# A change to a kernel

A Trainium2 kernel in raw Bass. Each change is traced through the code before it is run; then its result is given, and at the end why.

## The inputs

The reference program's inputs, by name, type and shape:

~~~text
x: float32 [16, 100, 512]
ctx_2048: float32 [16, 361, 512]
mask_BxS2_ik0: int32 [16, 361]
L0_xattn_ln1_w: float32 [512]
L0_xattn_ln1_b: float32 [512]
L0_xattn_ln2_w: float32 [512]
L0_xattn_ln2_b: float32 [512]
L0_xattn_maa_x: float32 [512]
L0_xattn_maa_w: float32 [512]
L0_xattn_maa_k: float32 [512]
L0_xattn_maa_v: float32 [512]
L0_xattn_maa_r: float32 [512]
L0_xattn_maa_g: float32 [512]
L0_xattn_maa_w1: float32 [512, 160]
L0_xattn_maa_w2: float32 [5, 32, 512]
L0_xattn_time_decay: float32 [512]
L0_xattn_decay_w1: float32 [512, 64]
L0_xattn_decay_w2: float32 [64, 512]
L0_xattn_faaaa: float32 [32, 16, 1]
L0_xattn_Wr: float32 [512, 512]
L0_xattn_Wk: float32 [512, 512]
L0_xattn_Wv: float32 [512, 512]
L0_xattn_Wg: float32 [512, 512]
L0_xattn_Wo: float32 [512, 512]
L0_xattn_gn_w: float32 [512]
L0_xattn_gn_b: float32 [512]
L0_xattn_fmaa_k: float32 [512]
L0_xattn_fmaa_r: float32 [512]
L0_xattn_fWk: float32 [512, 512]
L0_xattn_fWr: float32 [512, 512]
L0_xattn_fWv: float32 [512, 512]
L1_xattn_q_w: float32 [512, 512]
L1_xattn_q_b: float32 [512]
L1_xattn_kv_w: float32 [512, 1024]
L1_xattn_kv_b: float32 [1024]
L1_xattn_out_w: float32 [512, 512]
L1_xattn_out_b: float32 [512]
L1_xattn_postnorm_w: float32 [512]
L1_xattn_mlp_w1: float32 [512, 2048]
L1_xattn_mlp_b1: float32 [2048]
L1_xattn_mlp_w2: float32 [2048, 512]
L1_xattn_mlp_b2: float32 [512]
~~~

## The kernel

This version passes the check below. Parts that the changes do not touch are left out, as marked.

~~~python
from contextlib import ExitStack
import numpy as np
import concourse.bass as bass
from concourse import mybir
F32 = mybir.dt.float32
F32R = mybir.dt.float32r
I32 = mybir.dt.int32
ALU = mybir.AluOpType
ACT = mybir.ActivationFunctionType
P = 128
SEQS, LEN, C = 16, 100, 512
CTX = 361
CT = C // P
GROUPS = 4
GB = SEQS // GROUPS
GT = GB * LEN
TOK = SEQS * LEN
RH, RS = 32, 16
HPT = P // RS
MIX, MIXR = 5, 32
DECR = 64
AH, AD = 16, 32
KEYS = CTX + LEN
KT_N = 4
KT_W = 116
KPAD = KT_N * KT_W
FF = 4 * C
FT = FF // P
# ... lines 29 to 36 stand in the diff
MEM_AT = 16512
MEM_WORDS = 53200
STEPS = SEQS * CT
O_AT = KT_N * LEN
W_CHUNKS = 4
EARLY_W = 3
VECS = ["ln1_w", "ln1_b", "ln2_w", "ln2_b", "maa_x", "maa_w", "maa_k", "maa_v", "maa_r", "maa_g",
        "time_decay", "faaaa", "gn_w", "gn_b", "fmaa_k", "fmaa_r", "q_b", "k_b", "out_b",
        "postnorm_w", "mlp_b2"]
NVEC = len(VECS) * CT + FT
def spread(ap, axis, n):
    a = ap.unsqueeze(axis)
    return a.broadcast_to(list(a.shape[:axis]) + [n] + list(a.shape[axis + 1:]))
class Signal:
    def __init__(self, nc, ctx, name, per=1):
        self.sem, self.per = ctx.enter_context(nc.semaphore(name)), per
    def at(self, turn, k=None):
        k = self.per if k is None else k
        return turn * self.per + k
class Memory:
    def __init__(self, nc):
        self.nc, self.word = nc, 0
    def at(self, word):
        self.word = word
    def lay(self, name, shape, dt=F32):
# ... lines 62 to 65 left out
        return t[tuple(slice(None) for _ in shape)]
# ... lines 67 to 72 left out
class Results:
# ... lines 74 to 78 left out
    def bank(self, key):
        return self.banks[self.order[key] % len(self.banks)]
    def claim(self, eng, turn, key):
        i, n = self.order[key], len(self.banks)
        if i >= n:
            signal, k = self.readers[i - n]
            eng.wait_ge(signal.sem, signal.at(turn, k))
        else:
            signal, _ = self.readers[i::n][-1]
            eng.wait_ge(signal.sem, signal.at(turn, 0))
# ... lines 89 to 91 left out
    def take(self, eng, turn, key):
        i, n = self.order[key], len(self.banks)
        full = self.full[i % n]
        eng.wait_ge(full.sem, full.at(turn, i // n + 1))
        return self.banks[i % n]
def rwkv_perceiver(nc, xT, ctxT, mask, edgeT, s0T, vecs, v_row, w_mix1, w_mix2, w_dec1, w_dec2, w_kvrg,
                   w_off, w_q, w_kv, w_out, w_mlp1, w_mlp2, heads, heads_sum, heads_back, out):
    with ExitStack() as ctx:
        mem = Memory(nc)
        sb = mem.lay
        vec = sb("vec", [P, NVEC])
        heads_sb = sb("heads_sb", [P, 6 * P + 2 * P - HPT])
        ident = heads_sb[:, 0:P]
        block_ones = heads_sb[:, P:2 * P]
        pick = heads_sb[:, 2 * P:6 * P].rearrange("p (i n) -> p i n", i=4)
        window = heads_sb[:, 6 * P:]
# ... lines 108 to 127 left out
        ext = sb("ext", [P, CT, GB, LEN + 1])
        edge_sb = sb("edge_sb", [P, CT, GB])
# ... lines 130 to 145 left out
        ext3 = sb("ext3", [P, CT, GB, LEN + 1])
        edge3 = sb("edge3", [P, CT, GB])
        shift3 = tile_ct("shift3")
        half_2_at = mem.word
        xr_s, xk_s, kk_s = (mem.split(n, [P, CT, GT]) for n in ("xr", "xk", "kk"))
        rr = tile_ct("rr")
        q_out = tile_ct("q_out")
        w_off_s = [mem.split(f"w_{n}", [P, CT, C]) for n in ("o", "fr", "fk", "fv")] + [mem.split("w_q", [P, CT, C])]
        mem.at(phase_at)
        rec_in = [sb(f"rec_in{ct}", [P, 4, GT]) for ct in range(CT)]
# ... lines 156 to 165 stand in the diff
        mask_i = [sb(f"mask_i{p}", [P, CTX], I32) for p in range(2)]
        row_min, row_sum, row_inv = (sb(n, [P, 2, 4]) for n in ("row_min", "row_sum", "row_inv"))
        assert mem.word <= half_1_at
        mem.at(half_1_at)
        w_k, w_v = (mem.split(n, [P, CT, C]) for n in ("w_kk", "w_vv"))
        h_raw = tile_ct("h_raw", KPAD)
# ... lines 172 to 177 left out
        q_sb = [tile_ct(f"q_sb{p}", LEN) for p in range(2)]
        mask_r = [sb(f"mask_r{p}", [P, KPAD], F32R) for p in range(2)]
        ones_r = sb("ones_r", [P, LEN], F32R)
        v_bias = sb("v_bias", [P, C])
        probs = [sb(f"probs{n}", [P, KPAD]) for n in range(8)]
        pT = [sb(f"pT{a}", [P, KT_N, LEN]) for a in range(4)]
        inv_b = sb("inv_b", [P, 4, AD])
        inv_T = sb("inv_T", [P, LEN])
        o_T = [tile_ct(f"o_T{p}", LEN) for p in range(2)]
# ... lines 187 to 212 left out
        ps_all = ctx.enter_context(nc.psum_tensor("ps_all", [P, 8, 512], F32))
        bank = [ps_all[:, i, :] for i in range(8)]
        ps_v = ps_all[:, 0:4, 0:GT]
        def vcol(name, ct):
            i = VECS.index(name) * CT + ct
            return vec[:, i:i + 1]
        def bias1(m):
            return vec[:, len(VECS) * CT + m:len(VECS) * CT + m + 1]
        def by_seq(ap):
            return ap.rearrange("p (b l) -> p b l", b=GB)
        def group_cols(dram, g):
            return dram[:, :, bass.ds(g * GT, GT)].rearrange("c p n -> p c n")
        def sig(name, per=1):
            return Signal(nc, ctx, name, per)
# ... lines 227 to 229 left out
        for phase, number in (("kvrg", 4), ("off", 5), ("kv", 4), ("mlp", 2 * W_CHUNKS)):
            for n in range(number):
                weights_due[phase, n] = 16 + sum(16 for other, m in weights_due if m == n)
        def await_weights(eng, phase, n):
            eng.wait_ge(weights_in[n].sem, weights_due[phase, n])
# ... lines 235 to 254 left out
        k_ready, v_ready, r_ready, w_ready, g_ready = (sig(f"{n}_ready", CT) for n in "kvrwg")
        rec_stored = sig("rec_stored")
        readers = {"rank4": (mix_rank, 1), "rank1": (mix_rank, 2)}
        readers |= {("mix", j, ct): (mix_scaled, n * CT + ct + 1) for n, j in enumerate(MIX_ORDER) for ct in range(CT)}
        readers |= {("k", ct): (k_ready, ct + 1) for ct in range(CT)} | {("v", ct): (v_ready, ct + 1) for ct in range(CT)}
        readers |= {"dec1": (dec_rank, 1)} | {("r", ct): (r_ready, ct + 1) for ct in range(CT)}
# ... lines 261 to 276 stand in the diff
        yg_in = sig("yg_in")
        x3_in = sig("x3_in")
        y_centred = sig("y_centred", CT)
        y_square = sig("y_square", CT)
        y_std = sig("y_std")
        y_rstd = sig("y_rstd")
# ... lines 283 to 308 left out
        r1 = Results(nc, ctx, "r1_", bank[0:3], readers)
        readers = {(n, ct): (done, ct + 1) for n, done in (("fr", rr_ready), ("fk", relu_ready), ("fv", ff_ready), ("q", q_ready))
                   for ct in range(CT)}
        r2 = Results(nc, ctx, "r2_", bank[3:7], readers)
# ... lines 313 to 362 left out
        def _(sp):
# ... lines 364 to 378 left out
            def load_tile(g, ct):
                sp.dma_start(rec_in[ct], rec_mid[:, ct, :, bass.ds(g * GT, GT)].rearrange("k p n -> p k n")).then_inc(tile_in[ct].sem, 16)
                sp.dma_start(s0_in[ct], s0T[bass.ds(g, 1), :, ct].rearrange("o p q i b -> (o p) q i b")).then_inc(tile_in[ct].sem, 16)
# ... lines 382 to 388 left out
            for n, src in enumerate([w_off[m] for m in range(4)] + [w_q]):
                sp.dma_start(w_off_s[n][2], rows(src)).then_inc(weights_in[n].sem, 16)
            def rec_io(g, last):
                for ct in range(CT):
                    sp.wait_ge(y_ready.sem, y_ready.at(g, ct + 1))
# ... lines 394 to 457 left out
            def store_o(s):
                sp.wait_ge(o_done.sem, CT * (s + 1))
                sp.dma_start(o_mid[:, :, s * LEN:(s + 1) * LEN].rearrange("c p n -> p c n"), o_T[s % 2]).then_inc(o_stored[s % 2].sem, 16)
# ... lines 461 to 504 left out
        def _(pe):
            mm = nc.tensor.matmul
            pe.wait_ge(consts_set.sem, consts_set.per)
# ... lines 508 to 527 left out
            def projections(g, first, last_group):
                pe.wait_ge(mixx_ready.sem, mixx_ready.at(g))
                for key, lo, hi in (("rank4", 0, P), ("rank1", P, MIX * MIXR)):
                    ps = ra.claim(pe, g, key)
                    for kt in range(CT):
                        last = mm(ps[0:hi - lo, 0:GT], mix1[:, kt, lo:hi], scratch[:, kt, :], start=kt == 0, stop=kt == CT - 1)
                    ra.filled(last, key)
                if first:
                    pe.wait_ge(mix2_lo.sem, mix2_lo.per)
                pe.wait_ge(mix_t_lo.sem, mix_t_lo.at(g))
                for j in MIX_ORDER:
                    rows_j = slice(MIXR * (j % 4), MIXR * (j % 4) + MIXR)
                    w, t = (mix2a_s, mix_t4_s) if j < 4 else (mix2b_s, mix_t1_s)
                    for ct in range(CT):
                        ps = ra.claim(pe, g, ("mix", j, ct))
                        cols = slice(ct * P, (ct + 1) * P)
                        ra.filled(exact(ps[:, 0:GT], (w[0][rows_j, cols], w[1][rows_j, cols]), (t[0][rows_j, :], t[1][rows_j, :]), True, True),
                                  ("mix", j, ct))
                for n, name in enumerate("kvrg"):
                    if first:
                        pe.wait_ge(kvrg_lo.sem, n + 1)
                    pe.wait_ge(mixed_lo.sem, mixed_lo.at(g, n + 1))
                    if n == 2:
                        pe.wait_ge(mixed_ready.sem, mixed_ready.at(g))
                        ps = ra.claim(pe, g, "dec1")
                        for kt in range(CT):
                            last = mm(ps[0:DECR, 0:GT], dec1[:, kt, :], mixed_w[:, kt, :], start=kt == 0, stop=kt == CT - 1)
# ... lines 555 to 557 left out
                    if n == 3:
                        pe.wait_ge(dec_rank.sem, dec_rank.at(g))
                        for ct in range(CT):
                            ps = ra.claim(pe, g, ("dec2", ct))
                            ra.filled(mm(ps[:, 0:GT], dec2[:, ct * P:(ct + 1) * P], dec_t, start=True, stop=True), ("dec2", ct))
# ... lines 563 to 565 left out
                        mean_1(g + 1)
            mean_1(0)
            var_1(0)
            pe.wait_ge(loaded.sem, ALL_LOADED)
            projections(0, True, False)
            with pe.Fori(1, GROUPS - 1) as g:
                projections(g, False, False)
# ... lines 573 to 612 stand in the diff
                for ct in cts:
                    ps = r1.claim(pe, g, ("ymean", ct))
                    r1.filled(mm(ps[:, 0:GT], block_ones, y_s[2][:, ct, :], start=True, stop=True), ("ymean", ct))
            def y_var(g):
                ps = r1.claim(pe, g, "yvar")
                for ct in range(CT):
                    pe.wait_ge(y_square.sem, y_square.at(g, ct + 1))
                    last = mm(ps[0:RH, 0:GT], heads_sum_sb[:, ct, :], squares[:, ct, :], start=ct == 0, stop=ct == CT - 1)
                r1.filled(last, "yvar")
            def y_back(g):
                pe.wait_ge(y_rstd.sem, y_rstd.at(g))
                for ct in range(CT):
                    ps = r1.claim(pe, g, ("yback", ct))
                    r1.filled(mm(ps[:, 0:GT], heads_back_sb[:, ct, :], rstd[0:RH, :], start=True, stop=True), ("yback", ct))
            def y_project(g):
                pe.wait_ge(y_lo_set.sem, y_lo_set.at(g))
                for ct in range(CT):
                    project(r1, g, ("o", ct), w_off_s[0], ct, y_s)
            def mean_2(g):
                pe.wait_ge(x2_ready.sem, x2_ready.at(g))
                ps = r1.claim(pe, g, "mean2")
                for kt in range(CT):
                    last = mm(ps[:, 0:GT], mean_ones, x2[:, kt, :], start=kt == 0, stop=kt == CT - 1)
                r1.filled(last, "mean2")
            def var_2(g):
                pe.wait_ge(square3.sem, square3.at(g))
                ps = r1.claim(pe, g, "var2")
                for kt in range(CT):
                    last = mm(ps[:, 0:GT], mean_ones, squares[:, kt, :], start=kt == 0, stop=kt == CT - 1)
                r1.filled(last, "var2")
            def channel_mixing(g, n):
                if n is not None:
                    y_mean(n, (0, 1, 2))
                if g is not None:
                    pe.wait_ge(xrk_lo.sem, xrk_lo.at(g, CT))
                    for ct in range(CT):
                        project(r2, g, ("fr", ct), w_off_s[1], ct, xr_s)
# ... lines 650 to 681 left out
            pe.wait_ge(off_lo.sem, off_lo.per)
# ... lines 683 to 686 left out
            pe.wait_ge(kv_w_lo.sem, kv_w_lo.per)
# ... lines 688 to 708 left out
            def scores(M):
# ... lines 710 to 719 left out
                for a in range(4):
                    row = slice(AD * a, AD * a + 1)
# ... lines 722 to 772 left out
            await_weights(pe, "kv", 2)
# ... lines 774 to 822 left out
        def _(act):
# ... lines 824 to 826 left out
            act.wait_ge(consts_set.sem, consts_set.per)
# ... lines 828 to 830 left out
            def std_1(g):
                act.wait_ge(var_full.sem, var_full.at(g))
                af(std, bank[6][:, 0:GT], ACT.Sqrt, bias=eps[:, 0:1]).then_inc(std_ready.sem, 1)
            def affine_1(g):
                act.wait_ge(mixed_ready.sem, mixed_ready.at(g, 0))
                af(ext[:, :, :, 0], edge_sb, ACT.Copy).then_inc(ext_ready.sem, 1)
                act.wait_ge(normed.sem, normed.at(g))
                for ct in range(CT):
                    af(ext[:, ct, :, 1:LEN + 1], by_seq(xa[:, ct, :]), ACT.Identity,
                       bias=vcol("ln1_b", ct), scale=vcol("ln1_w", ct)).then_inc(ext_ready.sem, 1)
# ... lines 841 to 844 left out
            def projections(g, first, last_group):
# ... lines 846 to 849 left out
                for n, t in enumerate((mix_t4_s, mix_t1_s)):
                    act.wait_ge(mix_rank.sem, mix_rank.at(g, n + 1))
                    af(t[0], t[2], ACT.Copy).then_inc(mix_t_hi.sem, 1)
                for n in range(MIX - 1):
                    if first:
                        await_weights(act, "kvrg", n)
                        af(w_kvrg_s[n][0], w_kvrg_s[n][2], ACT.Copy).then_inc(kvrg_hi.sem, 1)
                    act.wait_ge(mixed_ready.sem, mixed_ready.at(g, n + 1))
                    af(mixed_s[n][0], mixed_s[n][2], ACT.Copy).then_inc(mixed_hi.sem, 1)
                act.wait_ge(rec_stored.sem, 80 * g)
                evict(g, "k", k_sb, ACT.Copy, k_ready)
                if not last_group:
                    square_1(g + 1)
                evict(g, "v", v_sb, ACT.Copy, v_ready)
# ... lines 864 to 867 left out
                evict(g, "r", r_sb, ACT.Copy, r_ready)
                if not last_group:
                    affine_1(g + 1)
                for ct in range(CT):
                    ps = ra.take(act, g, ("dec2", ct))
                    af(mixed_w[:, ct, :], ps[:, 0:GT], ACT.Exp, bias=vcol("time_decay", ct)).then_inc(dec_exp.sem, 1)
                for ct in range(CT):
                    act.wait_ge(dec_exp.sem, dec_exp.at(g, ct + 1))
                    af(by_seq(w_sb[:, ct, :])[:, :, 1:LEN], by_seq(mixed_w[:, ct, :])[:, :, 0:LEN - 1],
                       ACT.Exp, scale=-1.0).then_inc(w_ready.sem, 1)
                evict(g, "g", g_sb, ACT.Silu, g_ready)
            square_1(0)
            std_1(0)
            act.wait_ge(loaded.sem, ALL_LOADED)
            affine_1(0)
            for w in (mix2a_s, mix2b_s):
                af(w[0], w[2], ACT.Copy).then_inc(mix2_hi.sem, 1)
            projections(0, True, False)
            with act.Fori(1, GROUPS - 1) as g:
# ... lines 887 to 918 stand in the diff
                    act.wait_ge(k_full.sem, CT * (s - 1))
                    act.wait_ge(v_full.sem, CT * (s - 1))
                af(h_hi[s % 2], h_raw, ACT.Copy).then_inc(h_hi_set.sem, 1)
            act.wait_ge(y_ready.sem, CT * GROUPS)
            act.wait_ge(qb_ready.sem, 1)
            def channel_mixing(g, n):
# ... lines 925 to 934 left out
                if n is not None:
                    square_y(3)
                    ps = r1.take(act, n, "yvar")
                    af(std[0:RH, :], ps[0:RH, 0:GT], ACT.Sqrt, bias=eps[0:RH, 0:1], scale=1.0 / RS).then_inc(y_std.sem, 1)
                if g is not None:
                    for ct in range(CT + 1):
# ... lines 941 to 943 left out
                        if ct > 0:
                            act.wait_ge(kk_ready.sem, kk_ready.at(g, ct))
                            af(kk_s[0][:, ct - 1, :], kk_s[2][:, ct - 1, :], ACT.Copy).then_inc(kk_hi_set.sem, 1)
                if n is None:
                    for m, w in enumerate((w_k, w_v)):
                        await_weights(act, "kv", m)
                        af(w[0], w[2], ACT.Copy).then_inc(kv_w_hi.sem, 1)
                    act.wait_ge(h_pads_set.sem, 1)
                    split_h(0)
                if n is not None:
                    for ct in range(CT):
                        act.wait_ge(y_gated.sem, y_gated.at(n, ct + 1))
                        af(y_s[0][:, ct, :], y_s[2][:, ct, :], ACT.Copy).then_inc(y_hi_set.sem, 1)
                if g is not None:
                    act.wait_ge(x3_ready.sem, x3_ready.at(g))
                    af(kk_s[0], x3_raw, ACT.Copy).then_inc(x3_hi_set.sem, 1)
# ... lines 960 to 962 left out
                if g is not None:
                    act.wait_ge(q_stored.sem, 16 * g)
                    for ct in (0, 1):
                        ps = r2.take(act, g, ("q", ct))
                        af(q_out[:, ct, :], ps[:, 0:GT], ACT.Identity, bias=q_bias[:, ct:ct + 1], scale=-1.0 / AD).then_inc(q_ready.sem, 1)
# ... lines 968 to 970 left out
                if g is not None:
                    for ct in (2, 3):
                        ps = r2.take(act, g, ("q", ct))
                        af(q_out[:, ct, :], ps[:, 0:GT], ACT.Identity, bias=q_bias[:, ct:ct + 1], scale=-1.0 / AD).then_inc(q_ready.sem, 1)
                if n is not None:
                    act.wait_ge(xk_ready.sem, xk_ready.at(n, 0))
                    af(ext3[:, :, :, 0], edge3, ACT.Copy).then_inc(ext3_ready.sem, 1)
                    for ct in range(CT):
                        act.wait_ge(normed3.sem, normed3.at(n, ct + 1))
                        af(ext3[:, ct, :, 1:LEN + 1], by_seq(x_in3[:, ct, :]), ACT.Identity,
                           bias=vcol("ln2_b", ct), scale=vcol("ln2_w", ct)).then_inc(ext3_ready.sem, 1)
                    for m, (x_s, ready) in enumerate(((xr_s, xr_ready), (xk_s, xk_ready))):
                        for ct in range(CT):
                            act.wait_ge(ready.sem, ready.at(n, ct + 1))
                            af(x_s[0][:, ct, :], x_s[2][:, ct, :], ACT.Copy).then_inc(xrk_hi.sem, 1)
# ... lines 986 to 989 left out
            def keep_keys(s, m):
                act.wait_ge(k_full.sem, s * CT + m + 1)
                af(key_sb[s % 2][:, m, :], bank[6][:, 0:KPAD], ACT.Identity, bias=vcol("k_b", m)).then_inc(keys_set.sem, 1)
            def exponent(M, heads_p):
                act.wait_ge(min_ready.sem, M + 1)
                for a in heads_p:
                    af(probs[M % 2 * 4 + a][0:LEN, 0:KEYS], bank[a][0:LEN, 0:KEYS], ACT.Exp, bias=row_min[0:LEN, M % 2, a:a + 1], scale=-1.0,
                       accum_out=row_sum[0:LEN, M % 2, a:a + 1]).then_inc(p_ready.sem, 1)
            def keep_probs(M, a):
                act.wait_ge(t_full.sem, 4 * M + a + 1)
                af(pT[a][0:KT_W], bank[4 + a % 2][0:KT_W, 0:O_AT].rearrange("p (k n) -> p k n", k=KT_N), ACT.Copy).then_inc(pT_act.sem, 1)
            def keep_inv(M):
                act.wait_ge(inv_full.sem, M + 1)
                af(inv_T, bank[5][:, O_AT:O_AT + LEN], ACT.Copy).then_inc(inv_out.sem, 1)
            act.wait_ge(x3_stored.sem, 16 * GROUPS)
            act.wait_ge(q_stored.sem, 16 * GROUPS)
            act.wait_ge(pads_set.sem, pads_set.per)
# ... lines 1007 to 1032 left out
            def high_w(n):
                w = mlp_w[n]
                await_weights(act, "mlp", n)
                af(w[0], w[2], ACT.Copy).then_inc(mlp_w_hi.sem, 1)
            def high_mid(g):
                act.wait_ge(mid_ready.sem, mid_ready.at(g))
                act.wait_ge(hid_full.sem, hid_full.at(g, 0))
                af(mid_hi, mid, ACT.Copy).then_inc(mid_hi_set.sem, 1)
            def mlp(g, first, last_group):
                for f in range(FT):
                    if first and f % CT == 0:
# ... lines 1044 to 1048 left out
                    af(hid[f % 4], bank[4 + f % 2][:, 0:GT], ACT.Gelu_apprx_tanh, bias=bias1(f)).then_inc(hid_ready.sem, 1)
# ... lines 1050 to 1063 left out
            with act.Fori(1, GROUPS - 1) as g:
                mlp(g, False, False)
            mlp(GROUPS - 1, False, True)
        @block.gpsimd
        def _(pool):
            tt = nc.gpsimd.tensor_tensor
            with pool.Fori(0, GROUPS) as g:
                for n in range(MIX):
# ... lines 1072 to 1093 stand in the diff
                    tt(kk_s[2][:, ct, :], kk_s[2][:, ct, :], kk_s[2][:, ct, :], ALU.mult).then_inc(kk_ready.sem, 1)
            def split_h(s):
                pool.wait_ge(h_hi_set.sem, s + 1)
                tt(h_lo[s % 2], h_raw, h_hi[s % 2].bitcast(F32), ALU.subtract).then_inc(h_lo_set.sem, 1)
            for s in range(SEQS):
                split_h(s)
            pool.wait_ge(o_done.sem, STEPS)
            with pool.Fori(0, GROUPS) as g:
                for f in range(FT):
                    pool.wait_ge(hid_ready.sem, hid_ready.at(g, f + 1))
                    pool.wait_ge(hid_used.sem, hid_used.at(g, max(f - 3, 0)))
                    tt(hid_hi[f % 4], hid[f % 4], one.broadcast_to([P, GT]), ALU.mult).then_inc(hid_hi_set.sem, 1)
        @block.vector
        def _(dve):
# ... lines 1108 to 1113 left out
            def token_shift(dst, src, done):
                v.tensor_tensor(dst.rearrange("p c (b l) -> p c b l", b=GB), src[:, :, :, 0:LEN], src[:, :, :, 1:LEN + 1], ALU.subtract).then_inc(done.sem, 1)
            def mix_in(dst, moved, src, w, done):
                for ct in range(CT):
                    v.scalar_tensor_tensor(by_seq(dst[:, ct, :]), by_seq(moved[:, ct, :]), vcol(w, ct), src[:, ct, :, 1:LEN + 1],
                                           ALU.mult, ALU.add).then_inc(done.sem, 1)
            def centre_1(g):
                dve.wait_ge(mean_full.sem, mean_full.at(g))
                v.tensor_tensor(xa, xa, spread(bank[7][:, 0:GT], 1, CT), ALU.subtract).then_inc(centred_ready.sem, 1)
            def norm_1(g):
# ... lines 1124 to 1126 left out
                v.tensor_tensor(xa, xa, spread(rstd, 1, CT), ALU.mult).then_inc(normed.sem, 1)
# ... lines 1128 to 1131 left out
            def low_mixed(g, n):
                dve.wait_ge(mixed_hi.sem, mixed_hi.at(g, n + 1))
                v.tensor_tensor(mixed_s[n][1], mixed_s[n][2], mixed_s[n][0].bitcast(F32), ALU.subtract).then_inc(mixed_lo.sem, 1)
            def projections(g, first, last_group):
                for n, t in enumerate((mix_t4_s, mix_t1_s)):
                    dve.wait_ge(mix_t_hi.sem, mix_t_hi.at(g, n + 1))
                    v.tensor_tensor(t[1], t[2], t[0].bitcast(F32), ALU.subtract).then_inc(mix_t_lo.sem, 1)
                for n, j in enumerate(MIX_ORDER):
# ... lines 1140 to 1142 left out
                    for ct in range(CT):
                        ps = ra.take(dve, g, ("mix", j, ct))
                        v.scalar_tensor_tensor(dst[:, ct, :], ps[:, 0:GT], vcol(VECS[5 + j], ct), shift[:, ct, :],
                                               ALU.add, ALU.mult).then_inc(mix_scaled.sem, 1)
                    if first and n < MIX - 1:
                        w = w_kvrg_s[n]
                        dve.wait_ge(kvrg_hi.sem, n + 1)
                        v.tensor_tensor(w[1], w[2], w[0].bitcast(F32), ALU.subtract).then_inc(kvrg_lo.sem, 1)
# ... lines 1151 to 1159 left out
            v.tensor_scalar(q_bias, vec[:, i:i + CT], -1.0 / AD, None, ALU.mult).then_inc(qb_ready.sem, 1)
            norm_1(0)
            for n, w in enumerate((mix2a_s, mix2b_s)):
                dve.wait_ge(mix2_hi.sem, n + 1)
                v.tensor_tensor(w[1], w[2], w[0].bitcast(F32), ALU.subtract).then_inc(mix2_lo.sem, 1)
            projections(0, True, False)
            with dve.Fori(1, GROUPS - 1) as g:
# ... lines 1167 to 1210 stand in the diff
                v.tensor_tensor(w[1], w[2], w[0].bitcast(F32), ALU.subtract).then_inc(off_lo.sem, 1)
            def channel_mixing(g, n):
                if n is not None:
                    for ct in range(CT):
                        ps = r1.take(dve, n, ("ymean", ct))
                        v.scalar_tensor_tensor(y_s[2][:, ct, :], ps[:, 0:GT], -1.0 / RS, y_s[2][:, ct, :], ALU.mult, ALU.add).then_inc(y_centred.sem, 1)
# ... lines 1217 to 1222 left out
                if g is not None:
                    for ct in range(CT):
                        dve.wait_ge(kk_hi_set.sem, kk_hi_set.at(g, ct + 1))
                        v.tensor_tensor(kk_s[1][:, ct, :], kk_s[2][:, ct, :], kk_s[0][:, ct, :].bitcast(F32), ALU.subtract).then_inc(kk_lo_set.sem, 1)
                if n is None:
                    v.memset(h_raw[:, :, KEYS:KPAD], 0.0).then_inc(h_pads_set.sem, 1)
                    for m, w in enumerate((w_k, w_v)):
                        dve.wait_ge(kv_w_hi.sem, m + 1)
                        v.tensor_tensor(w[1], w[2], w[0].bitcast(F32), ALU.subtract).then_inc(kv_w_lo.sem, 1)
                if n is not None:
                    for ct in range(CT):
                        ps = r1.take(dve, n, ("yback", ct))
                        v.scalar_tensor_tensor(y_s[2][:, ct, :], ps[:, 0:GT], vcol("gn_w", ct), y_s[2][:, ct, :], ALU.mult, ALU.mult).then_inc(y_scaled.sem, 1)
                    dve.wait_ge(x3_in.sem, 48 * n + 48)
                    for ct in range(CT):
                        dve.wait_ge(y_scaled.sem, y_scaled.at(n, ct + 1))
                        v.scalar_tensor_tensor(y_s[2][:, ct, :], y_s[2][:, ct, :], vcol("gn_b", ct), gate[:, ct, :], ALU.add, ALU.mult).then_inc(y_gated.sem, 1)
                    for ct in range(CT):
                        dve.wait_ge(y_hi_set.sem, y_hi_set.at(n, ct + 1))
                        v.tensor_tensor(y_s[1][:, ct, :], y_s[2][:, ct, :], y_s[0][:, ct, :].bitcast(F32), ALU.subtract).then_inc(y_lo_set.sem, 1)
                    if g is None:
                        low_off(2)
                if g is not None:
                    for ct in range(CT):
                        ps = r2.take(dve, g, ("fv", ct))
                        dve.wait_ge(rr_ready.sem, rr_ready.at(g, ct + 1))
                        v.tensor_tensor(rr[:, ct, :], ps[:, 0:GT], rr[:, ct, :], ALU.mult).then_inc(ff_ready.sem, 1)
                    dve.wait_ge(x3_stored.sem, 16 * g)
                    for ct in range(CT):
                        dve.wait_ge(ff_ready.sem, ff_ready.at(g, ct + 1))
                        v.tensor_tensor(x3_raw[:, ct, :], x2[:, ct, :], rr[:, ct, :], ALU.add).then_inc(x3_ready.sem, 1)
                    dve.wait_ge(x3_hi_set.sem, x3_hi_set.at(g))
                    v.tensor_tensor(kk_s[1], x3_raw, kk_s[0].bitcast(F32), ALU.subtract).then_inc(x3_lo_set.sem, 1)
                if n is not None:
                    for ct in range(CT):
                        ps = r1.take(dve, n, ("o", ct))
                        v.tensor_tensor(x2[:, ct, :], ps[:, 0:GT], x_in3[:, ct, :], ALU.add).then_inc(x2_ready.sem, 1)
                    dve.wait_ge(x2_ready.sem, x2_ready.at(n))
                    ps = r1.take(dve, n, "mean2")
                    v.tensor_tensor(x_in3, x2, spread(ps[:, 0:GT], 1, CT), ALU.subtract).then_inc(centred3.sem, 1)
# ... lines 1263 to 1268 left out
                    for ct in range(CT):
                        v.tensor_tensor(x_in3[:, ct, :], x_in3[:, ct, :], rstd, ALU.mult).then_inc(normed3.sem, 1)
                    def mix3(x_s, ct, w, done):
                        v.scalar_tensor_tensor(by_seq(x_s[2][:, ct, :]), by_seq(shift3[:, ct, :]), vcol(w, ct), ext3[:, ct, :, 1:LEN + 1],
                                               ALU.mult, ALU.add).then_inc(done.sem, 1)
                    def low3(x_s, m, ct):
                        dve.wait_ge(xrk_hi.sem, xrk_hi.at(n, m * CT + ct + 1))
                        v.tensor_tensor(x_s[1][:, ct, :], x_s[2][:, ct, :], x_s[0][:, ct, :].bitcast(F32), ALU.subtract).then_inc(xrk_lo.sem, 1)
                    if g is None:
                        for p in range(2):
                            dve.wait_ge(y_stored[p].sem, 16 * CT // 2 * GROUPS)
                    for ct in range(CT):
                        dve.wait_ge(ext3_ready.sem, ext3_ready.at(n, ct + 2))
                        v.tensor_tensor(by_seq(shift3[:, ct, :]), ext3[:, ct, :, 0:LEN], ext3[:, ct, :, 1:LEN + 1], ALU.subtract).then_inc(shift3_ready.sem, 1)
# ... lines 1283 to 1300 left out
            v.tensor_copy(ones_r, one.broadcast_to([P, LEN])).then_inc(pads_set.sem, 1)
            dve.wait_ge(pads_set.sem, pads_set.per)
            def mask_keys(s):
                p = s % 2
                dve.wait_ge(mask_in[p].sem, 16 * (s // 2) + 16)
                v.tensor_scalar(mask_r[p][:, 0:CTX], mask_i[p], 0.0, MASKED, ALU.is_equal, ALU.mult).then_inc(mask_ready.sem, 1)
            def keep_values(s, m):
                dve.wait_ge(v_full.sem, s * CT + m + 1)
                v.tensor_tensor(val_sb[s % 2][0:KT_W, m, :], bank[7][0:KT_W, :], v_bias[0:KT_W, :], ALU.add).then_inc(v_set.sem, 1)
            def invert(M):
                dve.wait_ge(p_ready.sem, 4 * M + 4)
                v.reciprocal(row_inv[0:LEN, M % 2, :], row_sum[0:LEN, M % 2, :]).then_inc(inv_set.sem, 1)
                dve.wait_ge(inv_set.sem, 2 * M + 1)
                v.tensor_copy(inv_b[0:LEN], spread(row_inv[0:LEN, M % 2, :], 2, AD)).then_inc(inv_set.sem, 1)
            def least(M):
                dve.wait_ge(s_full.sem, M + 1)
                v.tensor_reduce(row_min[0:LEN, M % 2, :], ps_all[0:LEN, 0:4, 0:KEYS], mybir.AxisListType.X, ALU.min).then_inc(min_ready.sem, 1)
            def keep_probs(M, a):
                dve.wait_ge(t_full.sem, 4 * M + a + 1)
                v.tensor_copy(pT[a][0:KT_W], bank[4 + a % 2][0:KT_W, 0:O_AT].rearrange("p (k n) -> p k n", k=KT_N)).then_inc(pT_dve.sem, 1)
# ... lines 1321 to 1392 left out
def head_constants():
    row = np.arange(P)
    head, chan = row % HPT, row // HPT
    same = (head[:, None] == head[None, :]).astype(np.float32)
    pick = (same[:, None, :] * (chan[:, None, None] % 4 == np.arange(4)[None, :, None])).astype(np.float32)
    window = np.zeros((P, 2 * P - HPT), np.float32)
# ... lines 1399 to 1401 left out
    for ct in range(CT):
# ... lines 1403 to 1449 left out
~~~

## The check

Each version is built for the chip and then run in the instruction-level simulator with its race detector on. The run must end, and the outputs must be finite and agree with the reference within bounds. A version can fail by a data race, a semaphore race, a deadlock, NaN or inf, wrong values, a read of memory that it has not written, or a refusal by the build. The simulator fills memory that was never written with NaN and refuses most reads of bytes that still belong to an earlier tile.

## Change 1, to the kernel above

~~~diff
--- before.py
+++ after.py
@@ -29,8 +29,10 @@
 QUADS = RS // 4
 UNITS = CT * QUADS
 RING = 4
-SUM_LAG = 3
-REC_DRAIN = 4
+SUM_LAG = 2
+HALF = 2
+TILES = GROUPS * CT
+ALL_UNITS = GROUPS * UNITS
 MIX_ORDER = [1, 2, 3, 4, 0]
 LN_EPS, RMS_EPS = 1e-5, 1e-6
 MASKED = 3.0e38
@@ -156,10 +158,10 @@
         assert phase_at + 2 * 4 * GT == half_1_at
         s0_in = [sb(f"s0_in{ct}", [P, QUADS, 4, GB]) for ct in range(CT)]
         mem_rec_in, mem_w_v = mem.word, phase_at + 4 * CT * C
-        v_hi2, v_lo2 = ([sb(f"{n}{p}", [P, GT], F32R) for p in range(2)] for n in ("v_hi2_", "v_lo2_"))
         ring = [sb(f"ring{n}", [P, 4, GT]) for n in range(RING)]
-        rk2, bonus2, y_out = (sb(n, [P, 2, GT]) for n in ("rk2", "bonus2", "y_out"))
-        pick_r = sb("pick_r", [P, 4, P], F32R)
+        y_out = sb("y_out", [P, 2, GT])
+        rk, bonus = (sb(n, [P, GT]) for n in ("rk", "bonus"))
+        f_ones = sb("f_ones", [P, CT, P])
         mem.at(phase_at)
         w_o = sb("w_o", [P, CT, C])
         b_at = mem.word
@@ -261,16 +263,17 @@
         readers |= {("dec2", ct): (dec_exp, ct + 1) for ct in range(CT)} | {("g", ct): (g_ready, ct + 1) for ct in range(CT)}
         ra = Results(nc, ctx, "ra", bank[0:5], readers)
         tile_in = [sig(f"tile_in{ct}") for ct in range(CT)]
-        v_hi_set, v_lo_set = sig("v_hi_set", CT), sig("v_lo_set", CT)
-        vals_full = sig("vals_full", UNITS)
-        start_state = sig("start_state", UNITS)
-        outer_ready = sig("outer_ready", UNITS)
-        scanned = sig("scanned", UNITS)
-        weighed = sig("weighed", UNITS)
-        summed = sig("summed", UNITS)
-        rk_ready = sig("rk_ready", CT)
-        bonus_full = sig("bonus_full", CT)
-        bonus_ready = sig("bonus_ready", CT)
+        f_set = sig("f_set", CT)
+        vals_full = sig("vals_full", HALF)
+        start_state = sig("start_state", HALF)
+        outer_ready = sig("outer_ready", HALF)
+        scanned = sig("scanned", HALF)
+        weighed = sig("weighed")
+        summed = sig("summed")
+        rk_ready = sig("rk_ready")
+        bonus_full = sig("bonus_full")
+        bonus_out = sig("bonus_out")
+        bonus_ready = sig("bonus_ready")
         y_ready = sig("y_ready", CT)
         y_stored = [sig(f"y_stored{p}") for p in range(2)]
         off_hi, off_lo = sig("off_hi", 5), sig("off_lo", 5)
@@ -573,40 +576,44 @@
             projections(GROUPS - 1, False, True)
             pe.wait_ge(w_ready.sem, w_ready.at(GROUPS - 1))
             pe.wait_ge(g_ready.sem, g_ready.at(GROUPS - 1))
-            def recurrence(g, u, first):
-                if u < UNITS:
-                    ct, q = divmod(u, QUADS)
-                    if q == 0:
-                        pe.wait_ge(v_lo_set.sem, v_lo_set.at(g, ct + 1))
-                    if u > 0 or not first:
-                        pe.wait_ge(outer_ready.sem, outer_ready.at(g, u))
+            def spread_values(U, h):
+                g, u = divmod(U, UNITS)
+                ct, q = divmod(u, QUADS)
+                if q == 0 and h == 0:
+                    pe.wait_ge(tile_in[ct].sem, 32 * g + 32)
+                if U > 0:
+                    pe.wait_ge(scanned.sem, scanned.at(U - 1, h + 1))
+                for i in (2 * h, 2 * h + 1):
+                    rows_i = slice(32 * i, 32 * i + 32)
+                    last = mm(bank[i][:, 1:GT], pick[rows_i, q, :], rec_in[ct][rows_i, 1, 0:GT - 1], start=True, stop=True)
+                last.then_inc(vals_full.sem, 1)
+            def sum_states(X):
+                T, q = divmod(X, QUADS)
+                if q == 0 and T > 0:
+                    pe.wait_ge(y_ready.sem, T)
+                pe.wait_ge(weighed.sem, X + 1)
+                col = P - HPT - HPT * q
+                for i in range(4):
+                    last = mm(bank[4][32 * i:32 * i + 32, 0:GT], window[:, col:col + 32], ring[X % RING][:, i, :], start=q == 0, stop=False)
+                if q == 3:
+                    pe.wait_ge(bonus_ready.sem, T + 1)
                     for i in range(4):
-                        rows_i = slice(32 * i, 32 * i + 32)
-                        mm(ps_v[:, i, :], pick_r[rows_i, q, :], v_hi2[ct % 2][rows_i, :], start=True, stop=False)
-                        last = mm(ps_v[:, i, :], pick_r[rows_i, q, :], v_lo2[ct % 2][rows_i, :], start=False, stop=True)
-                    last.then_inc(vals_full.sem, 1)
-                    if q == 1:
-                        pe.wait_ge(rk_ready.sem, rk_ready.at(g, ct + 1))
-                        if ct >= 2 or not first:
-                            pe.wait_ge(bonus_ready.sem, bonus_ready.at(g, ct - 1))
-                        mm(bank[6 + ct % 2][:, 0:GT], block_ones, rk2[:, ct % 2, :], start=True, stop=True).then_inc(bonus_full.sem, 1)
-                x = u - SUM_LAG
-                if x < UNITS and (x >= 0 or not first):
-                    ct, q = divmod(x, QUADS)
-                    pe.wait_ge(weighed.sem, weighed.at(g, x + 1))
-                    if q == 0 and (ct >= 2 or not first):
-                        pe.wait_ge(y_ready.sem, y_ready.at(g, ct - 1))
-                    for i in range(4):
-                        row = P - HPT - HPT * (4 * i + q)
-                        last = mm(bank[4 + ct % 2][:, 0:GT], window[:, row:row + P], ring[x % RING][:, i, :], start=q == 0 and i == 0, stop=q == 3 and i == 3)
-                    last.then_inc(summed.sem, 1)
-            for u in range(UNITS):
-                recurrence(0, u, True)
-            with pe.Fori(1, GROUPS - 1) as g:
-                for u in range(UNITS):
-                    recurrence(g, u, False)
-            for u in range(UNITS + REC_DRAIN):
-                recurrence(GROUPS - 1, u, False)
+                        last = mm(bank[4][32 * i:32 * i + 32, 0:GT], ident[:, 32 * i:32 * i + 32], bonus, start=False, stop=True)
+                last.then_inc(summed.sem, 1)
+            def sum_bonus(T):
+                pe.wait_ge(rk_ready.sem, T + 1)
+                if T > 0:
+                    pe.wait_ge(bonus_out.sem, T)
+                mm(bank[5][:, 0:GT], f_ones[:, T % CT, :], rk, start=True, stop=True).then_inc(bonus_full.sem, 1)
+            pe.wait_ge(f_set.sem, f_set.per)
+            for U in range(ALL_UNITS + SUM_LAG):
+                if U < ALL_UNITS:
+                    for h in range(HALF):
+                        spread_values(U, h)
+                if U >= SUM_LAG:
+                    sum_states(U - SUM_LAG)
+                if U < ALL_UNITS and U % QUADS == 1:
+                    sum_bonus(U // QUADS)
             pe.wait_ge(y_ready.sem, CT * GROUPS)
             def y_mean(g, cts):
                 pe.wait_ge(yg_in.sem, 16 * g + 16)
@@ -887,32 +894,40 @@
                 projections(g, False, False)
             projections(GROUPS - 1, False, True)
             act.wait_ge(g_ready.sem, g_ready.at(GROUPS - 1))
-            af(pick_r, pick, ACT.Copy)
-            def high_v(g, ct, used):
-                act.wait_ge(tile_in[ct].sem, 32 * g + 32)
-                act.wait_ge(vals_full.sem, used)
-                af(v_hi2[ct % 2], rec_in[ct][:, 1, :], ACT.Copy).then_inc(v_hi_set.sem, 1)
-            def recurrence(g, u, first, last):
+            for ct in range(CT):
+                af(f_ones[:, ct, :], block_ones, ACT.Copy, scale=vcol("faaaa", ct)).then_inc(f_set.sem, 1)
+            def start_states(U, h):
+                g, u = divmod(U, UNITS)
                 ct, q = divmod(u, QUADS)
-                act.wait_ge(tile_in[ct].sem, 32 * g + 32)
-                if u >= RING or not first:
-                    act.wait_ge(summed.sem, summed.at(g, u - RING + 1))
-                af(ring[u % RING].rearrange("p j (b l) -> p j b l", b=GB)[:, :, :, 0], s0_in[ct][:, q], ACT.Copy).then_inc(start_state.sem, 1)
-                if q == 0 and ct < CT - 1:
-                    high_v(g, ct + 1, vals_full.at(g, u))
-                elif q == 0 and not last:
-                    high_v(g + 1, 0, vals_full.at(g, u))
-            high_v(0, 0, 0)
-            for u in range(UNITS):
-                recurrence(0, u, True, False)
-            with act.Fori(1, GROUPS - 1) as g:
-                for u in range(UNITS):
-                    recurrence(g, u, False, False)
-            for n in range(5):
-                await_weights(act, "off", n)
-                af(w_off_s[n][0], w_off_s[n][2], ACT.Copy).then_inc(off_hi.sem, 1)
-            for u in range(UNITS):
-                recurrence(GROUPS - 1, u, False, True)
+                if q == 0 and h == 0:
+                    act.wait_ge(tile_in[ct].sem, 32 * g + 32)
+                act.wait_ge(vals_full.sem, vals_full.at(U, h + 1))
+                af(ps_v.rearrange("p j (b l) -> p j b l", b=GB)[:, 2 * h:2 * h + 2, :, 0], s0_in[ct][:, q, 2 * h:2 * h + 2, :],
+                   ACT.Copy).then_inc(start_state.sem, 1)
+            def keep_y(T):
+                act.wait_ge(summed.sem, QUADS * (T + 1))
+                if T >= 2:
+                    act.wait_ge(y_stored[T % 2].sem, 16 * (T // 2))
+                af(y_out[:, T % 2, :], bank[4][:, 0:GT], ACT.Copy).then_inc(y_ready.sem, 1)
+            def keep_bonus(T):
+                if T > 0:
+                    act.wait_ge(summed.sem, QUADS * T)
+                act.wait_ge(bonus_full.sem, T + 1)
+                af(bonus, bank[5][:, 0:GT], ACT.Copy).then_inc(bonus_out.sem, 1)
+            for U in range(ALL_UNITS + SUM_LAG):
+                T, q = divmod(U, QUADS)
+                if U < ALL_UNITS:
+                    for h in range(HALF):
+                        start_states(U, h)
+                if q == 1:
+                    if T > 0:
+                        keep_y(T - 1)
+                    if T < TILES:
+                        keep_bonus(T)
+                n, turn = divmod(U - (GROUPS - 1) * UNITS, 3)
+                if 0 <= n < 5 and turn == 2:
+                    await_weights(act, "off", n)
+                    af(w_off_s[n][0], w_off_s[n][2], ACT.Copy).then_inc(off_hi.sem, 1)
             def split_h(s):
                 act.wait_ge(h_in.sem, 32 * s + 32)
                 if s >= 2:
@@ -1072,22 +1087,24 @@
                     pool.wait_ge(mix_scaled.sem, mix_scaled.at(g, (n + 1) * CT))
                     m = (mixed_s[n][2] if n < MIX - 1 else mixed_w).rearrange("p c (b l) -> p c b l", b=GB)
                     tt(m, m, ext[:, :, :, 1:LEN + 1], ALU.add).then_inc(mixed_ready.sem, 1)
-            def low_v(g, ct):
-                pool.wait_ge(v_hi_set.sem, v_hi_set.at(g, ct + 1))
-                tt(v_lo2[ct % 2], rec_in[ct][:, 1, :], v_hi2[ct % 2].bitcast(F32), ALU.subtract).then_inc(v_lo_set.sem, 1)
-            def recurrence(g, last):
-                for u in range(UNITS):
-                    ct, q = divmod(u, QUADS)
-                    if q == 0 and ct < CT - 1:
-                        low_v(g, ct + 1)
-                    elif q == 0 and not last:
-                        low_v(g + 1, 0)
-                    pool.wait_ge(scanned.sem, scanned.at(g, u + 1))
-                    tt(ring[u % RING], ring[u % RING], spread(rec_in[ct][:, 2, :], 1, 4), ALU.mult).then_inc(weighed.sem, 1)
-            low_v(0, 0)
-            with pool.Fori(0, GROUPS - 1) as g:
-                recurrence(g, False)
-            recurrence(GROUPS - 1, True)
+            def bonus_product(T):
+                ct = T % CT
+                pool.wait_ge(tile_in[ct].sem, 32 * (T // CT) + 32)
+                if T > 0:
+                    pool.wait_ge(bonus_full.sem, T)
+                tt(rk, rec_in[ct][:, 2, :], rec_in[ct][:, 0, :], ALU.mult).then_inc(rk_ready.sem, 1)
+            def bonus_values(T):
+                pool.wait_ge(bonus_out.sem, T + 1)
+                tt(bonus, bonus, rec_in[T % CT][:, 1, :], ALU.mult).then_inc(bonus_ready.sem, 1)
+            pool.wait_ge(g_ready.sem, g_ready.at(GROUPS - 1))
+            for U in range(ALL_UNITS):
+                T, q = divmod(U, QUADS)
+                if q == 0:
+                    bonus_product(T)
+                if q == 3:
+                    bonus_values(T)
+                pool.wait_ge(scanned.sem, scanned.at(U))
+                tt(ring[U % RING], ring[U % RING], spread(rec_in[T % CT][:, 2, :], 1, 4), ALU.mult).then_inc(weighed.sem, 1)
             with pool.Fori(0, GROUPS) as g:
                 for ct in range(CT):
                     pool.wait_ge(relu_ready.sem, relu_ready.at(g, ct + 1))
@@ -1167,44 +1184,27 @@
                 projections(g, False, False)
             projections(GROUPS - 1, False, True)
             dve.wait_ge(g_ready.sem, g_ready.at(GROUPS - 1))
-            def recurrence(g, u, first):
+            def outer(U, h):
+                g, u = divmod(U, UNITS)
                 ct, q = divmod(u, QUADS)
-                if u < UNITS:
-                    k, vals, r, w = (rec_in[ct][:, n, :] for n in range(4))
-                    if q == 0:
-                        dve.wait_ge(tile_in[ct].sem, 32 * g + 32)
-                        if ct >= 2 or not first:
-                            dve.wait_ge(bonus_full.sem, bonus_full.at(g, ct - 1))
-                        v.scalar_tensor_tensor(rk2[:, ct % 2, :], r, vcol("faaaa", ct), k, ALU.mult, ALU.mult).then_inc(rk_ready.sem, 1)
-                    states = ring[u % RING].rearrange("p j (b l) -> p j b l", b=GB)
-                    dve.wait_ge(vals_full.sem, vals_full.at(g, u + 1))
-                    if u >= RING or not first:
-                        dve.wait_ge(summed.sem, summed.at(g, u - RING + 1))
-                    v.tensor_tensor(states[:, :, :, 1:LEN], spread(by_seq(k)[:, :, 0:LEN - 1], 1, 4),
-                                    ps_v.rearrange("p j (b l) -> p j b l", b=GB)[:, :, :, 0:LEN - 1], ALU.mult).then_inc(outer_ready.sem, 1)
-                    dve.wait_ge(outer_ready.sem, outer_ready.at(g, u + 1))
-                    dve.wait_ge(start_state.sem, start_state.at(g, u + 1))
-                    for i in range(4):
-                        row = ring[u % RING][:, i, :]
-                        last = v.tensor_tensor_scan(row, w, row, 0.0, ALU.mult, ALU.add)
-                    last.then_inc(scanned.sem, 1)
-                    if q == 2:
-                        dve.wait_ge(bonus_full.sem, bonus_full.at(g, ct + 1))
-                        v.tensor_tensor(bonus2[:, ct % 2, :], bank[6 + ct % 2][:, 0:GT], vals, ALU.mult).then_inc(bonus_ready.sem, 1)
-                c = ct - 1
-                if q == 3 and (c >= 0 or not first):
-                    dve.wait_ge(summed.sem, summed.at(g, ct * QUADS))
-                    dve.wait_ge(bonus_ready.sem, bonus_ready.at(g, ct))
-                    if c >= 2 or not first:
-                        dve.wait_ge(y_stored[c % 2].sem, 32 * g + 16 * (c // 2))
-                    v.tensor_tensor(y_out[:, c % 2, :], bank[4 + c % 2][:, 0:GT], bonus2[:, c % 2, :], ALU.add).then_inc(y_ready.sem, 1)
-            for u in range(UNITS):
-                recurrence(0, u, True)
-            with dve.Fori(1, GROUPS - 1) as g:
-                for u in range(UNITS):
-                    recurrence(g, u, False)
-            for u in range(UNITS + REC_DRAIN):
-                recurrence(GROUPS - 1, u, False)
+                if q == 0 and h == 0:
+                    dve.wait_ge(tile_in[ct].sem, 32 * g + 32)
+                vals = ps_v.rearrange("p j (b l) -> p j b l", b=GB)[:, 2 * h:2 * h + 2, :, 1:LEN]
+                dve.wait_ge(start_state.sem, start_state.at(U, h + 1))
+                v.tensor_tensor(vals, spread(by_seq(rec_in[ct][:, 0, :])[:, :, 0:LEN - 1], 1, 2), vals, ALU.mult).then_inc(outer_ready.sem, 1)
+            def scan(U, h):
+                if h == 0 and U >= RING:
+                    dve.wait_ge(summed.sem, U - RING + 1)
+                dve.wait_ge(outer_ready.sem, outer_ready.at(U, h + 1))
+                w = rec_in[U // QUADS % CT][:, 3, :]
+                for i in (2 * h, 2 * h + 1):
+                    last = v.tensor_tensor_scan(ring[U % RING][:, i, :], w, bank[i][:, 0:GT], 0.0, ALU.mult, ALU.add)
+                last.then_inc(scanned.sem, 1)
+            for U in range(ALL_UNITS):
+                for h in range(HALF):
+                    outer(U, h)
+                for h in range(HALF):
+                    scan(U, h)
             def low_off(n):
                 w = w_off_s[n]
                 dve.wait_ge(off_hi.sem, n + 1)
~~~

### Trace

1. Hunks in order.
   - Constants: `SUM_LAG = 2`, `HALF`, `TILES` = 16, `ALL_UNITS` = 64. `REC_DRAIN` goes.
   - SBUF: `v_hi2`, `v_lo2`, `rk2`, `bonus2` and `pick_r` go. `rk` and `bonus` (400 words each) and `f_ones` (512) come, and `y_out` moves.
   - Semaphores: most become per half or per tile, with `f_set` and `bonus_out` new.
   - PE: fp32 value spread into banks 0-3, state sum in bank 4, bonus in bank 5.
   - ACT: `f_ones`, start states into PSUM, `keep_y`, `keep_bonus`, and the off weights interleaved.
   - Pool: bonus products and weighing.
   - DVE: in-place PSUM outer product, then a scan from PSUM into `ring`.

2. Space. Outside the ring, the old buffers took 1600 + 2400 + 512 = 4512 words. The new ones take 800 + 800 + 512 = 2112, so the region shrinks. `mem_rec_in` is taken before the changed lines and keeps its value.

3. Column contents. PE writes `bank[i][:, 1:GT]` from `rec_in[ct][rows_i, 1, 0:GT - 1]`, so column t holds v[t-1], 399 columns. Is column 0 left unwritten? ACT writes columns 0, 100, 200 and 300 from `s0_in[ct][:, q, 2h:2h+2, :]`, shape [P,2,4] on both sides, which closes column 0 and replaces the cross-sequence values. DVE multiplies columns 1..99 of each sequence by k columns 0..98, both [P,2,4,99]. This matches the old product.

4. Operand rules. `outer` has one PSUM input and one SBUF input, with fp32 PSUM output. The scan reads `w` from SBUF and `bank[i]` from PSUM. Each has only one PSUM tensor input. The scan is still w·state + x. The line that sets w at each sequence start is not printed, but the old scan needed the same value.

5. Banks 0-3 between engines. For U=0, PE writes banks 0,1 (`vals_full` 1) and banks 2,3 (2). ACT waits 1 and 2, then gives `start_state` 1 and 2. DVE waits those, gives `outer_ready` 1 and 2, then `scanned` 1 and 2. For U=1, PE h=0 waits `scanned.at(0, 1)` = 1 and rewrites banks 0,1 while DVE scans banks 2,3: different banks. Its h=1 waits 2. ACT follows `vals_full` 3. At U=63, PE waits 125 and 126, with 128 as the final `scanned` value. Each handover has a wait.

6. Row tiles. The spread uses K=32 row tile i into bank i only, so no two row tiles share a bank. `sum_states` uses K=128 into four column tiles of bank 4, which are separate quadrants. The Trainium skill's PSUM page makes the zero region bank × quadrant, so each i needs its own start. `start=q == 0` inside the i loop supplies it, and no other start reaches bank 4 until the next tile.

7. Window arithmetic. The old row was 120 - 8(4i+q) with 128 output rows. The new `col` is 120 - 8q with 32 rows at base 32i. Head h lands at 8q + h + 32i either way. For q=3, col=96 and the slice is 96:128, within 248. The bonus is added by `ident[:, 32i:32i+32]`, which puts row 32i+m of `bonus` at output row 32i+m.

8. Bonus arithmetic. Old: block_ones times r·f·k. New: `f_ones[p, m]` = f[p]·block_ones[p, m], against rk = `rec_in` index 2 times index 0, which is r·k. Pool multiplies by index 1, v. `T % CT` picks the right tile. The sum is equal.

9. Is `ACT.Copy` with a [P,1] scale legal? The ScalarE page of the Trainium skill describes func(scale·in + bias), with scale an immediate or a per-partition pointer. No printed line of the old kernel pairs Copy with a pointer scale, so a small doubt about the builder remains.

10. Single buffers.
   - `rk`: Pool waits `bonus_full` T, so PE has read T-1.
   - Bank 5: PE waits `bonus_out` T, so ACT has read it.
   - `bonus`: ACT waits `summed` 4T, after the ident matmuls of T-1. Pool then waits `bonus_out` T+1, and PE waits `bonus_ready` T+1.
   - Bank 4: PE at q=0 waits `y_ready` T.
   - `y_out`: for T=2 ACT waits `y_stored[0]` 16, for T=15 it waits `y_stored[1]` 112. That equals the old 32g + 16(c//2) = 96 + 16.

11. Ring. `scan(U, 0)` waits `summed` U-3, so unit U-4 is summed. For U=4 that is 1. Pool waits `scanned.at(U)` = 2U+2, both halves, and PE waits `weighed` X+1. The in-place Pool multiply stays on the same partitions.

12. Deadlock, first tile. U=0: PE spreads. U=1: PE spreads, then `sum_bonus(0)` waits `rk_ready` 1, given by Pool before its first weighing. ACT at U=1 does `keep_bonus(0)`. U=2: PE does sum(0), needing `weighed` 1. U=3: Pool's `bonus_values(0)` needs `bonus_out` 1, already available. U=5: PE does sum(3), then `sum_bonus(1)`; ACT does `keep_y(0)` on `summed` 4, then `keep_bonus(1)`. U=6: PE's sum(4) needs `y_ready` 1, given at ACT's U=5. No cycle.

13. Middle and tail. Scan(U) needs sum(U-4), issued by PE at U-2, before spread(U). At U=64 and 65 PE does sums 62 and 63. ACT at U=65 has q=1, T=16: `keep_y(15)` waits `summed` 64, and `T < TILES` skips the bonus. `y_ready` ends at 16 = CT·GROUPS.

14. Off weights. U-48 with turn 2 gives U = 50, 53, 56, 59, 62 for n = 0..4, five increments. SP's weight loads are coded before `rec_io`, so ACT does not wait on something behind `y_ready`.

15. Reloading `rec_in[ct]` and `s0_in[ct]`. SP waits `y_ready.at(g, ct + 1)`. That follows `summed`, which follows weighing, both scans, start states, `bonus_ready` and the spreads of the tile. All readers are covered. Every engine has passed its `tile_in` wait for that tile as well.

16. DVE no longer produces `y_ready`. Can it run early into the next phase's memory? Only `def low_off` follows the loop, and channel mixing for n begins with `r1.take` of a PE result issued after PE's final `y_ready` wait. Pool next waits `relu_ready`. ACT waits `y_ready` itself.

17. Entry. PE waits `w_ready` and `g_ready` before banks 0-4, and ACT's own Exp and Silu reads precede. `rk`, `ring`, `bonus` and `y_out` follow `g_ready` as well as `tile_in`, directly or through a chain. `f_ones` is written after `g_ready` only, at phase_at + 14656, where the old `pick_r` stood at + 17056. Which projection buffer shares those words, and whether a store still reads it, stands in left-out lines. PE waits `f_set` 4 before use.

18. Weighing. The handovers, arithmetic and counts all close. The riskiest new access is the in-place PSUM work shared by PE, ACT and DVE, closed by `pe.wait_ge(scanned.sem, scanned.at(U - 1, h + 1))` with the `start_state` wait. The unseen overlap of `f_ones` and the pointer scale on Copy are residual risks. The version is expected to pass.

Verdict before the run: it passes the check (chance of passing: 78 in 100).

### Result

The version passed the check. It also gave the right result on a Trainium2 chip.

## Why change 1 passed

A near version failed with a data race:

~~~text
PsumBankConflict: PSUM bank conflict (core 0): Activation WRITE(ps_all) and the earlier DVE WRITE(ps_all) both use PSUM bank 0, partitions 0-31, and nothing orders them: the earlier instruction is DVE instruction #149 and engine Activation is only synchronized with DVE instructions through #148.
Prior Instruction I-12451 : DVE TensorTensor wait:S[vals_full]>=1 out=[dt.float32@ps_all_set+1:[[4096, 128], [512, 2], [100, 4], [1, 99]]] in=[dt.float32@rec_in0_143_set:[[1600, 128], [0, 2], [100, 4], [1, 99]], dt.float32@ps_all_set+1:[[4096, 128], [512, 2], [100, 4], [1, 99]]] op=AluOpType.mult  update:S[outer_ready]++1
[cut]
~~~

From that version to this one:

~~~diff
--- before.py
+++ after.py
@@ -1191,5 +1191,5 @@
                     dve.wait_ge(tile_in[ct].sem, 32 * g + 32)
                 vals = ps_v.rearrange("p j (b l) -> p j b l", b=GB)[:, 2 * h:2 * h + 2, :, 1:LEN]
-                dve.wait_ge(vals_full.sem, vals_full.at(U, h + 1))
+                dve.wait_ge(start_state.sem, start_state.at(U, h + 1))
                 v.tensor_tensor(vals, spread(by_seq(rec_in[ct][:, 0, :])[:, :, 0:LEN - 1], 1, 2), vals, ALU.mult).then_inc(outer_ready.sem, 1)
             def scan(U, h):
@@ -1197,5 +1197,4 @@
                     dve.wait_ge(summed.sem, U - RING + 1)
                 dve.wait_ge(outer_ready.sem, outer_ready.at(U, h + 1))
-                dve.wait_ge(start_state.sem, start_state.at(U, h + 1))
                 w = rec_in[U // QUADS % CT][:, 3, :]
                 for i in (2 * h, 2 * h + 1):
~~~

The easiest place to break is the new sharing of banks 0-3 inside one half unit. PE spreads the values. `start_states` on ACT writes columns 0, 100, 200 and 300 of each bank, and `outer` on DVE reads and rewrites the 99 columns after each of those. The bytes are disjoint, but the banks and partitions are the same. The Trainium skill's PSUM page says two engines on one bank × 32-partition quadrant collide even at different addresses, and the message applies the same rule: "bank 0, partitions 0-31, and nothing orders them".

In the near version `outer` waited on `vals_full.at(U, h + 1)`, which is also ACT's condition, so PE's one increment released both engines. The message shows the DVE TensorTensor with `wait:S[vals_full]>=1` against an Activation write. The `start_state` wait stood in `scan`, after that product.

The passing version puts `dve.wait_ge(start_state.sem, start_state.at(U, h + 1))` before the product. The order becomes PE, ACT, DVE, and since ACT itself waited on `vals_full`, PE's result is covered too. The scan needs no second wait, because DVE has already passed this one. `pe.wait_ge(scanned.sem, scanned.at(U - 1, h + 1))` closes the loop back to PE.

The trace in hindsight. The forecast was right. Step 5 decided it: PE gives `vals_full` 1, ACT gives `start_state` 1, and only then DVE works on banks 0 and 1; at U=63 PE waits 125 and 126, which recounts. Step 18 named this same access and wait.

The result settles step 9's doubt about a `[P,1]` scale on `ACT.Copy`: it builds and gives right values. It also shows, for the simulator's run, that the overlap doubted in step 17 does no harm; which projection buffer `f_ones` overlays still stands in left-out lines. Steps 14 and 15 rested partly on SP lines left out, and step 16 on unprinted calls that follow `def low_off`.

To carry over. When a change lets a second engine write some columns of a PSUM bank that another engine updates in place, check that one engine waits on the other's own signal, directly or through a chain. A shared wait on the producer orders neither, and disjoint columns do not help.
